# A change to a kernel

A Trainium2 kernel in raw Bass. Each change is traced through the code before it is run; then its result is given, and at the end why.

## The inputs

From the reference program:

~~~python
kernel_name = 'mk_decoder_postln_d1_seqx_r8_ee6d6b'
~~~

The reference program's inputs, by name, type and shape:

~~~text
x: float32 [2, 512, 128]
ctx_1024: float32 [2, 154, 128]
L0_attn_Wq: float32 [128, 128]
L0_attn_Wk: float32 [128, 128]
L0_attn_Wv: float32 [128, 128]
L0_attn_Wf: float32 [128, 16]
L0_attn_Wbet: float32 [128, 16]
L0_attn_Wo: float32 [128, 128]
L0_attn_delta: float32 [16]
L0_attn_lamb_params: float32 [128]
L0_attn_norm_weight: float32 [128]
L0_attn_gate_w1: float32 [128, 8]
L0_attn_gate_w2: float32 [8, 128]
L0_xattn_Wq: float32 [128, 128]
L0_xattn_bq: float32 [128]
L0_xattn_Wk: float32 [128, 128]
L0_xattn_bk: float32 [128]
L0_xattn_Wv: float32 [128, 128]
L0_xattn_bv: float32 [128]
L0_xattn_Wo: float32 [128, 128]
L0_xattn_bo: float32 [128]
L0_ffn_keys: float32 [16, 128]
L0_ffn_w1: float32 [16, 512, 128]
L0_ffn_b1: float32 [16, 512]
L0_ffn_w2: float32 [16, 128, 512]
L0_ffn_b2: float32 [16, 128]
L0_ffn_rw: float32 [16, 128]
L0_ffn_rb: float32 [16]
~~~

## The kernel

This version passes the check below. Parts that the changes do not touch are left out, as marked.

~~~python
from contextlib import ExitStack
import concourse.bass as bass
from concourse import mybir
F32 = mybir.dt.float32
F32R = mybir.dt.float32r
U32 = mybir.dt.uint32
ALU = mybir.AluOpType
ACT = mybir.ActivationFunctionType
AX = mybir.AxisListType
P = 128
B, S, D = 2, 512, 128
H, DH = 16, 8
TB = S // P
G = TB * H
C = 154
CR = C - P
NQ = H // 4
E, F = 16, 512
FC = F // P
TOPK = 4
LAMBDA_LOWER = 0.25
L2_EPS = 1e-6
NORM_EPS = 1e-5
SM_SCALE = DH ** -0.5
LNEXP = "natural_log_exp_and_others"
GELU_SET = "gelu_and_others"
def bc(ap, axis, n):
    v = ap.unsqueeze(axis)
    shape = list(v.shape)
    shape[axis] = n
    return v.broadcast_to(tuple(shape))
def decoder_layer(nc, xTok, xT, ctxT, wqkv, wsmall, gw2, wo, cols, rowsb, xw, keysrw, b2, w1T, w2T, b1T, consts, out):
    ctx = ExitStack()
    with ctx:
        def sb(name, shape, dt=F32):
            return ctx.enter_context(nc.sbuf_tensor(name, shape, dt))
        def sem(name):
            return ctx.enter_context(nc.semaphore(name))
        def f(ap):
            return ap.bitcast(F32)
        PS = ctx.enter_context(nc.psum_tensor("PS", [P, 8, 512], F32))
# ... lines 42 to 76 left out
        KS = sb("KS", [P, B, NQ, 4, C], F32R)
# ... lines 78 to 81 left out
        hid = sb("hid", [P, 2, FC, S])
        sq, qsq, beta, kinv, qtok, kbeta, prod, gateh = (hid[:, i // FC, i % FC, :] for i in range(2 * FC))
        gateh = gateh[0:DH, :]
        fgt = sb("fgt", [P, S])
# ... lines 86 to 91 left out
        M = sb("M", [P, DH, DH + 1, G])
        U = Akk[:].rearrange("p k (j g) -> p k j g", g=G)
# ... lines 94 to 108 left out
        QS = sb("QS", [P, NQ, S], F32R)
# ... lines 110 to 121 left out
        top8 = sb("top8", [P, TB, 8])
        idx8 = sb("idx8", [P, TB, 8], U32)
        idx4 = sb("idx4", [P, TB, TOPK])
        w4 = sb("w4", [P, TB, TOPK])
        wsum = sb("wsum", [P, TB])
        oneh = sb("oneh", [P, TB * TOPK, E])
        gates = sb("gates", [P, B * TB, E])
        gatesT = xsol[0:E, :]
        gslot = sb("gslot", [P, 2, TB])
        w1H = sb("w1H", [P, 2, F], F32R)
        w1L = sb("w1L", [P, 2, F], F32R)
        w1_sb = wrep[:, 0, :, :].rearrange("p j n -> p (j n)").rearrange("p (k n) -> p k n", k=2)
        w2_sb = wrep[:, 1, :, :].rearrange("p j n -> p (j n)").rearrange("p (k c n) -> p k c n", k=2, c=FC)
        b1_sb = sb("b1_sb", [P, 2, FC])
        fin = x_sb
        scratch = Pt[:].rearrange("p r s -> p (r s)")
        kx = scratch[:, 0:NQ * B * C].rearrange("p (q n) -> p q n", q=NQ)
        vx = scratch[:, NQ * B * C:NQ * B * C + 2 * B * D].rearrange("p (k b n) -> p k b n", k=2, b=B)
        kE = scratch[:, 4 * S - E:]
        scratch = Osb[:].rearrange("p q s -> p (q s)")
        kxS = scratch[:, 0:NQ * B * C].bitcast(F32R).rearrange("p (q n) -> p q n", q=NQ)
        ctxR = scratch[:, NQ * B * C:NQ * B * C + B * 4 * 32].rearrange("p (b a n) -> p b a n", b=B, a=4)
        softtmp = scratch[:, 4 * S - D:]
        names = """ld_first ld_attn ld_late kk_free pool_set wrepv_ready w3_ready ctxR_ready lamb_abs lamb_ln lamb_ready wrep_ready
        k_ready q_ready zb_ready zf_ready gh_ready g2_ready ksum_ready ksq_ready kcp_ready ghc_ready beta_ready
        f_ready gate_ready qsq_ready qcp_ready kinv_ready qinv_ready kvec_ready qss_ready qn_ready
        rep_ready rep_used eliminated zeros_ready kk_ready tr_ready m_ready solved qsT_ready okv_ready oT_ready og_ready
        ogsq_ready ogms_ready ogr_ready attn_ready attny_ready stats_ready rstd_ready x1_ready x1T_ready x1T_sb
        xq_ready qh_ready ql_ready ms_ready mx_ready nmx_ready nm_ready mh_ready qm_ready sc_ready p_ready pv_done
        ox_sb xt_ready on_ready onT_ready onT_sb xy_ready x2_ready x2T_ready x2H_ready x2L_ready lg_ready xsq_ready
        w4_diff w4_ready g_ready gT_ready gT_sb acc_in_ready acc_init keysq_ready key_ready kE_sb kx_ready kx_sb
        vx_ready vx_sb rc_ready ks_ready v_ready cE_ready kxS_ready pool_rows factor_row ws_ready gslot_ready
        dve_chain act_chain pool_chain h_ready gelu_ready y_ready acc_done out_done fin_ready"""
        s = {n: sem(n) for n in names.split()}
        ld_w1 = [sem(f"ld_w1_{i}") for i in range(2)]
        ld_w2 = [sem(f"ld_w2_{i}") for i in range(2)]
        ld_b1 = [sem(f"ld_b1_{i}") for i in range(2)]
        wh_ready = [sem(f"wh_ready_{i}") for i in range(2)]
        block = ctx.enter_context(nc.Block())
        N_FIRST, N_ATTN, N_LATE = 5, 12, 6
        FIRST = ["k", "q", "ksum", "zb", "zf", ("rep", 0), ("rep", 1), "gh", ("rep", 2), ("rep", 3), ("rep", 4), "g2",
                 ("rep", 5), ("rep", 6)]
        FRONT = (FIRST + [("rep", 7), ("rep", 8), ("rep", 9), ("tr", 0), ("tr", 1)]
                 + [item for m in range(2, 8) for item in (("rep", m + 8), ("tr", m))],
                 FIRST + [("tr", m) for m in range(4)] + [("rep", n) for n in range(7, DH + 4)]
                 + [("tr", m) for m in range(4, 8)] + [("rep", n) for n in range(DH + 4, 2 * DH)])
        def front_bank(b, item):
            return FRONT[b].index(item) % 4
        def front_read(item, b):
            if isinstance(item, tuple):
                kind, n = item
                return ("rep_used", 16 * b + n + 1) if kind == "rep" else ("m_ready", 8 * b + n + 1)
            return {"q": "qcp_ready", "k": "kcp_ready", "zb": "beta_ready", "zf": "f_ready", "ksum": "kinv_ready",
                    "gh": "ghc_ready", "g2": "gate_ready"}[item], b + 1
        def h_bank(b, n):
            return n % 2 if b == 0 else (0, 1, 6, 7)[n % 4]
        def y_bank(u):
            return 2 + u % 2
        TAIL = dict(solutions=21, head_outputs=22, head_squares=25, attn_projection=27, x1_rows=29,
                    x1_transposes=31, cross_queries=32, score_maxima=33, maxima=41, scores=44, head_rows=47,
                    norm_transposes=48, cross_projection=49, x2_rows=51, x2_transposes=53, logits=54,
                    weigh=55, gate_transposes=58, bias_rows=59)
        GATES_0 = 1
        POOL_ROW, POOL_COLUMNS = 5, 4
        def update_rows(engine, scratch, k, i0, i1, step, halves=(0, 1), signal="pool_rows"):
            ni, nj = i1 - i0, DH + 1 - i0
            upd = scratch[:, 0:ni * nj * G].rearrange("p (i j g) -> p i j g", i=ni, j=nj)
            if 0 in halves:
                step(engine.tensor_tensor(upd, bc(M[:, k, i0:i1, :], 2, nj), bc(U[:, k, i0 - 1:, :], 1, ni), ALU.mult))
            if 1 in halves:
                step(engine.tensor_tensor(M[:, i0:i1, i0:, :], M[:, i0:i1, i0:, :], upd, ALU.subtract), signal)
        @block.sync
        def _(sp):
            for n, (dst, src) in enumerate((
                    (wqkv_sb[:], wqkv), (xT_sb[:, 0], xT[:, 0]), (wsmall_sb[:], wsmall), (cols_sb[:], cols),
                    (const_sb[:, 0:2 * P], consts[:, 0:2 * P]), (gw2_sb[:], gw2), (rows_sb[:, 0:D], rowsb[0]),
                    (ctxT_sb[:], ctxT), (xT_sb[:, 1], xT[:, 1]), (const_sb[:, 2 * P:], consts[:, 2 * P:]),
                    (x_sb[:], xTok), (wo_sb[:], wo))):
                sp.dma_start(dst, src).then_inc(s["ld_first" if n < N_FIRST else "ld_attn"], 16)
            for dst, src in ((rows_sb[:, D:2 * D], rowsb[1]), (rows_sb[:, 2 * D:3 * D], rowsb[2]),
                             (rows_sb[:, 3 * D:], rowsb[3]), (xw_sb, xw), (keysrw_sb, keysrw), (b2_sb, b2)):
                sp.dma_start(dst[:], src).then_inc(s["ld_late"], 16)
            def of(t, e, names):
                return t[e] if isinstance(e, int) else t[bass.ds(e, 1)].rearrange(f"o p {names} -> (o p) {names}")
            def first_weights(k, e, done):
                sp.wait_ge(s["ws_ready"], done)
                sp.dma_start(w1_sb[:, k, :], of(w1T, e, "n")).then_inc(ld_w1[k], 16)
            def second_weights(k, e, done, gelus):
                sp.wait_ge(s["gelu_ready"], gelus)
                sp.dma_start(b1_sb[:, k, :], of(b1T, e, "n")).then_inc(ld_b1[k], 16)
                sp.wait_ge(s["y_ready"], done)
                sp.dma_start(w2_sb[:, k, :, :], of(w2T, e, "c n")).then_inc(ld_w2[k], 16)
            def loop_weights(b, i, k):
                second_weights(k, sp.snap(i * 2 + k), sp.snap(i * 2 + (E * b + k - 1)),
                               sp.snap(i * (2 * FC) + FC * (E * b + k - 1)))
                first_weights(k, sp.snap(i * 2 + (k + 2)), sp.snap(i * 2 + (E * b + k + 1)))
            sp.wait_ge(s["rep_used"], 24)
            for k in range(2):
                sp.dma_start(w1_sb[:, k, :], w1T[k]).then_inc(ld_w1[k], 16)
                sp.dma_start(b1_sb[:, k, :], b1T[k]).then_inc(ld_b1[k], 16)
            for k in range(2):
                first_weights(k, 2 + k, 1 + k)
            sp.wait_ge(s["rep_used"], 32)
            for k in range(2):
                sp.dma_start(w2_sb[:, k, :, :], w2T[k]).then_inc(ld_w2[k], 16)
            with sp.Fori(1, E // 2 - 1) as i:
                for k in range(2):
                    loop_weights(0, i, k)
            for k in range(2):
                second_weights(k, E - 2 + k, E - 3 + k, FC * (E - 3 + k))
                first_weights(k, k, E - 1 + k)
            with sp.Fori(0, E // 2 - 1) as i:
                for k in range(2):
                    loop_weights(1, i, k)
            for k in range(2):
                second_weights(k, E - 2 + k, 2 * E - 3 + k, FC * (2 * E - 3 + k))
            for b in range(B):
                sp.wait_ge(s["fin_ready"], TB * (b + 1))
                sp.dma_start(out[:, b], fin[:, b]).then_inc(s["out_done"], 16)
            sp.wait_ge(s["out_done"], 16 * B)
        @block.tensor
        def _(pe):
            mm = nc.tensor.matmul
            def inc(ins, name):
                ins.then_inc(s[name], 1)
            def keep_warm(bank, n):
                for _ in range(n):
                    mm(PS[:, bank, :], ident, xT_sb[:, 0, :], start=True, stop=True)
            def front(b, item):
                n = FRONT[b].index(item)
                bank = n % 4
                before = FRONT[b][bank:n:4]
                if before:
                    name, value = front_read(before[-1], b)
                    pe.wait_ge(s[name], value)
                elif b:
                    name, value = front_read(FRONT[b - 1][bank::4][-1], b - 1)
                    pe.wait_ge(s[name], value)
                xt = xT_sb[:, b, :]
                o = PS[:, bank, :]
                if item == "q":
                    for t in range(TB):
                        last = mm(o[:, t * P:(t + 1) * P], xt[:, t * P:(t + 1) * P], wq, start=True, stop=True)
                    inc(last, "q_ready")
                elif item == "k":
                    inc(mm(o, wqkv_sb[:, 1, :], xt, start=True, stop=True), "k_ready")
                elif item == "zb":
                    inc(mm(o, wfb[:, 1, :], xt, start=True, stop=True), "zb_ready")
                elif item == "zf":
                    inc(mm(o, wfb[:, 0, :], xt, start=True, stop=True), "zf_ready")
                elif item == "ksum":
                    pe.wait_ge(s["ksq_ready"], b + 1)
                    inc(mm(o, headones, sq, start=True, stop=True), "ksum_ready")
                elif item == "gh":
                    inc(mm(o[0:DH, :], gw1, xt, start=True, stop=True), "gh_ready")
                elif item == "g2":
                    pe.wait_ge(s["ghc_ready"], b + 1)
                    inc(mm(o, gw2_sb[:], gateh, start=True, stop=True), "g2_ready")
                elif item[0] == "rep":
                    kv, j = divmod(item[1], DH)
                    if (b, item) == (0, ("rep", DH)):
                        pe.wait_ge(s["wrepv_ready"], 1)
                    inc(mm(o, wrep[:, kv, j, :], xt, start=True, stop=True), "rep_ready")
                else:
                    half, t = divmod(item[1], TB)
                    pe.wait_ge(s["kk_ready"], DH * b + 4 * (half + 1))
                    for jj in range(4):
                        last = nc.tensor.transpose(o[:, jj * P:(jj + 1) * P],
                                                   Akk[:, 4 * half + jj, t * P:(t + 1) * P], ident)
                    inc(last, "tr_ready")
            def solutions(b):
                pe.wait_ge(s["solved"], b + 1)
                for t in range(TB):
                    last = nc.tensor.transpose(PS[:, 4, t * P:(t + 1) * P], xsol[:, t * P:(t + 1) * P], ident)
                inc(last, "qsT_ready")
            def head_outputs(b, js):
                for j in js:
                    pe.wait_ge(s["okv_ready"], DH * b + j + 1)
                    last = mm(PS[:, 5, :], sel[:, j, :], Akv[:, j, :], start=(j == 0), stop=(j == DH - 1))
                if j == DH - 1:
                    inc(last, "oT_ready")
            def head_squares(b):
                pe.wait_ge(s["ogsq_ready"], b + 1)
                inc(mm(PS[:, 6, :], headones, osq[:], start=True, stop=True), "ogms_ready")
            def attn_projection(b):
                pe.wait_ge(s["attn_ready"], b + 1)
                for t in range(TB):
                    last = mm(PS[:, 7, t * P:(t + 1) * P], attn[:, t * P:(t + 1) * P], wo_sb[:],
                              start=True, stop=True)
                inc(last, "attny_ready")
            def x1_transposes(b):
                pe.wait_ge(s["x1_ready"], TB * (b + 1))
                for t in range(TB):
                    last = nc.tensor.transpose(PS[:, 4, t * P:(t + 1) * P], x1[:, t, :], ident)
                inc(last, "x1T_ready")
            def cross_queries(b):
                pe.wait_ge(s["x1T_sb"], b + 1)
                for qd in (1, 2, 3, 0):
                    inc(mm(PS[0:96, 4 + qd, :], w3[:, 0, qd, :, :].rearrange("p r n -> p (r n)"), x1T[:],
                           start=True, stop=True), "xq_ready")
            def score_maxima(b, ns):
                for n in ns:
                    t, qd = divmod(n, NQ)
                    if n < 2:
                        pe.wait_ge(s["ql_ready"], NQ * (b + 1))
                    else:
                        pe.wait_ge(s["mx_ready"], NQ * TB * b + n - 1)
                    for k in range(2):
                        last = mm(PS[:, 4 + 2 * (n % 2) + k, 0:2 * C], QS[0:96, qd, t * P:(t + 1) * P],
                                  KS[0:96, b, qd, 2 * k:2 * k + 2, :].rearrange("p h c -> p (h c)"),
                                  start=True, stop=True)
                    inc(last, "ms_ready")
            def maxima_transposes(b):
                pe.wait_ge(s["nmx_ready"], b + 1)
                for t in range(TB):
                    last = nc.tensor.transpose(PS[:, 4, t * P:(t + 1) * P], nmx[:, t, :], ident)
                inc(last, "nm_ready")
            def scores(b, i):
                qd, st = divmod(i, 5)
                if i < 2:
                    pe.wait_ge(s["qm_ready"], b + 1)
                else:
                    pe.wait_ge(s["p_ready"], 20 * b + i - 1)
                keys = Kr[:, b, qd, :, :].rearrange("p a n -> p (a n)") if st == 0 else KS[:, b, qd, st - 1, 0:P]
                inc(mm(PS[:, 6 + i % 2, :], keys, QS[:, qd, :], start=True, stop=True), "sc_ready")
            def values(b, i):
# ... lines 348 to 351 left out
                if st == 0:
                    last = mm(PS[:, 4 + qd % 2, :], Vr[:, b, qd, :, :].rearrange("p a n -> p (a n)"),
                              Pt[:, i % 4, :], start=True, stop=False, skip_group_check=True)
                else:
                    a = st - 1
                    last = mm(PS[32 * a:32 * a + 32, 4 + qd % 2, :], Vm[:, b, 4 * qd + a, :], Pt[:, i % 4, :],
                              start=False, stop=True, tile_position=(0, 32 * a), skip_group_check=True)
                inc(last, "pv_done")
            def cross_step(b, i):
                values(b, i)
                if i < 18:
                    scores(b, i + 2)
            def head_rows(b):
                for t in range(TB):
                    pe.wait_ge(s["ox_sb"], NQ * (b + 1))
                    for qd in range(NQ):
                        last = nc.tensor.transpose(PS[:, 4 + t, qd * P:(qd + 1) * P],
                                                   Osb[:, qd, t * P:(t + 1) * P], ident)
                    inc(last, "xt_ready")
            def norm_transposes(b):
                pe.wait_ge(s["on_ready"], b + 1)
                for t in range(TB):
                    last = nc.tensor.transpose(
                        PS[:, 4, t * P:(t + 1) * P],
                        On[:, t * H:(t + 1) * H, :].rearrange("p h k -> p (h k)"), ident)
                inc(last, "onT_ready")
            def cross_projection(b):
                pe.wait_ge(s["onT_sb"], b + 1)
                for t in range(TB):
                    last = mm(PS[:, 5, t * P:(t + 1) * P], OnT[:, t * P:(t + 1) * P], xwo, start=True, stop=True)
                inc(last, "xy_ready")
            def x2_transposes(b):
                pe.wait_ge(s["x2_ready"], TB * (b + 1))
                for t in range(TB):
                    last = nc.tensor.transpose(PS[:, 6, t * P:(t + 1) * P], x2[:, b, t, :], ident)
                inc(last, "x2T_ready")
            def logits(b):
                pe.wait_ge(s["rc_ready"], 1)
                pe.wait_ge(s["x2L_ready"], b + 1)
                for t in range(TB):
                    o, blk = PS[:, 7, t * E:(t + 1) * E], slice(t * P, (t + 1) * P)
                    mm(o, x2H[:, b, blk], rcH[:], start=True, stop=False)
                    mm(o, x2H[:, b, blk], rcL[:], start=False, stop=False)
                    last = mm(o, x2L[:, b, blk], rcH[:], start=False, stop=True)
                inc(last, "lg_ready")
            def gate_transposes(b):
                pe.wait_ge(s["g_ready"], b + 1)
                for t in range(TB):
                    last = nc.tensor.transpose(PS[0:E, 4, t * P:(t + 1) * P], gates[:, b * TB + t, :], ident)
                inc(last, "gT_ready")
            def bias_rows(b):
                pe.wait_ge(s["gT_sb"], b + 1)
                for t in range(TB):
                    last = mm(PS[:, 5, t * P:(t + 1) * P], gatesT[:, t * P:(t + 1) * P], b2_sb[:], start=True, stop=True)
                inc(last, "acc_in_ready")
            def setup():
                pe.wait_ge(s["ld_late"], 16 * N_LATE)
                pe.wait_ge(s["w3_ready"], 1)
                pe.wait_ge(s["keysq_ready"], 1)
                inc(mm(PS[:, 4, 0:E], onesq[:], keysq[:], start=True, stop=True), "key_ready")
                pe.wait_ge(s["ctxR_ready"], 1)
                for b in range(B):
                    mm(PS[:, 5, b * D:(b + 1) * D], ctxT_sb[:, b, 0:P], xwv, start=True, stop=True)
# ... lines 415 to 424 left out
            def up_chunk(b, u, c, r=0):
                k, n = u % 2, FC * u + c
                if c == 0:
                    pe.wait_ge(s["ws_ready"], r + (E * b + u + 1))
                if b == 0 and n >= 2 or b == 1 and n < 2:
                    pe.wait_ge(s["gelu_ready"], FC * E * b + n - 1)
                elif b == 1 and n >= 4:
                    pe.wait_ge(s["gelu_ready"], r * FC + (FC * E * b + n - 3))
                o, blk = PS[:, h_bank(b, n), :], slice(c * P, (c + 1) * P)
                mm(o, w1H[:, k, blk], x2H[:, b, :], start=True, stop=False)
                mm(o, w1H[:, k, blk], x2L[:, b, :], start=False, stop=False)
                inc(mm(o, w1L[:, k, blk], x2H[:, b, :], start=False, stop=True), "h_ready")
            def down_block(b, u, t, r=0):
                if t == 0:
                    pe.wait_ge(ld_w2[u % 2], r * 8 + 16 * ((E * b + u) // 2 + 1))
                    pe.wait_ge(s["gelu_ready"], r * FC + FC * (E * b + u + 1))
                    if E * b + u >= 2:
                        pe.wait_ge(s["acc_done"], r * TB + TB * (E * b + u - 1))
                for c in range(FC):
                    last = mm(PS[:, y_bank(u), t * P:(t + 1) * P], hid[:, u % 2, c, t * P:(t + 1) * P],
                              w2_sb[:, u % 2, c, :], start=(c == 0), stop=(c == FC - 1))
                if t == TB - 1:
                    inc(last, "y_ready")
            pe.wait_ge(s["zeros_ready"], 1)
            for _ in range(3):
                mm(PS[:, 7, :], zeros[:, 0:P], zeros, start=True, stop=True)
            pe.wait_ge(s["ld_first"], 16 * N_FIRST)
            pe.wait_ge(s["wrep_ready"], 1)
            for item in FRONT[0][:5]:
                front(0, item)
            pe.wait_ge(s["wrep_ready"], 2)
            for item in FRONT[0][5:11]:
                front(0, item)
            pe.wait_ge(s["ld_attn"], 16 * (N_ATTN - N_FIRST))
            for item in FRONT[0][11:]:
                front(0, item)
            setup()
            for item in ("k", "q", "ksum", "zb", "zf", "gh", "g2"):
                front(1, item)
            pe.wait_ge(s["eliminated"], 1)
            for n in range(3):
                front(1, ("rep", n))
            solutions(0)
            head_outputs(0, range(DH))
            front(1, ("rep", 3))
            head_squares(0)
            front(1, ("rep", 4))
            front(1, ("rep", 5))
            attn_projection(0)
            front(1, ("rep", 6))
            x1_transposes(0)
            cross_queries(0)
            front(1, ("tr", 0))
            front(1, ("tr", 1))
            pe.wait_ge(s["ks_ready"], 1)
            early = {1: ("tr", 2), 3: ("tr", 3), 6: ("rep", 7), 8: ("rep", 8), 11: ("rep", 9)}
            for n in range(NQ * TB):
                score_maxima(0, (n,))
                if n in early:
                    front(1, early[n])
            maxima_transposes(0)
            front(1, ("rep", 10))
            keep_warm(5, 1)
            pe.wait_ge(s["v_ready"], 1)
# ... lines 489 to 492 left out
            for i in range(20):
                cross_step(0, i)
                if i in early:
                    front(1, early[i])
            head_rows(0)
            norm_transposes(0)
            cross_projection(0)
            front(1, ("rep", 15))
            x2_transposes(0)
            logits(0)
# ... lines 503 to 552 left out
        def _(act):
            A = nc.scalar.activation
            count = {}
            def step(ins, name="act_chain"):
                ins.then_inc(s[name], 1)
                count[name] = count.get(name, 0) + 1
                act.wait_ge(s[name], count[name])
            def copy(dst, src, name):
                step(nc.scalar.copy(dst, src), name)
            def norm_tables(norm):
                nc.scalar.preload_act_table_set(LNEXP)
                norm(1)
            def rsqrt(dst, src, name, scale=1.0, eps=L2_EPS):
                step(A(dst, src, ACT.Ln, bias=epst[:, 0:1] if eps == L2_EPS else epst[:, 1:2], scale=scale))
                step(A(dst, dst, ACT.Exp, scale=-0.5), name)
            def query_norms(b):
                act.wait_ge(s["qss_ready"], b + 1)
                rsqrt(qinv[:], qss[:], "qinv_ready")
            def front(b):
                bank = {x: PS[:, front_bank(b, x), :] for x in FRONT[b]}
                act.wait_ge(s["k_ready"], b + 1)
                step(A(sq, bank["k"], ACT.Square), "ksq_ready")
                if b:
                    act.wait_ge(s["kk_free"], b)
                copy(kbeta, bank["k"], "kcp_ready")
                act.wait_ge(s["q_ready"], b + 1)
                step(A(qsq, bank["q"], ACT.Square), "qsq_ready")
                act.wait_ge(s["ksum_ready"], b + 1)
                rsqrt(kinv, bank["ksum"], "kinv_ready")
                copy(qtok, bank["q"], "qcp_ready")
                if b == 0:
                    query_norms(b)
                act.wait_ge(s["zb_ready"], b + 1)
                step(A(beta, bank["zb"], ACT.Sigmoid), "beta_ready")
                act.wait_ge(s["zf_ready"], b + 1)
                step(A(fgt[:], bank["zf"], ACT.Sigmoid, bias=delta_col), "f_ready")
                act.wait_ge(s["gh_ready"], b + 1)
                copy(gateh, bank["gh"][0:DH, :], "ghc_ready")
                act.wait_ge(s["g2_ready"], b + 1)
                step(A(gateT[:, b, :], bank["g2"], ACT.Sigmoid), "gate_ready")
                nc.scalar.preload_act_table_set(LNEXP)
            def states(b, ms):
                for m in ms:
                    half, t = divmod(m, TB)
                    act.wait_ge(s["tr_ready"], 2 * TB * b + m + 1)
                    copy(M[:, :, 4 * half:4 * half + 4, t * H:(t + 1) * H].rearrange("p i j h -> p j h i"),
                         PS[:, front_bank(b, ("tr", m)), :].rearrange("p (j h i) -> p j h i", j=4, h=H), "m_ready")
            def head_squares(b):
                act.wait_ge(s["og_ready"], b + 1)
                step(A(osq[:], og[:], ACT.Square), "ogsq_ready")
            def head_norms(b):
                act.wait_ge(s["ogms_ready"], b + 1)
                rsqrt(orr[:], PS[:, 6, :], "ogr_ready", scale=1.0 / DH, eps=NORM_EPS)
            def layer_rstd(n):
                act.wait_ge(s["stats_ready"], n)
                rsqrt(rstd[:], mv[:, :, 1], "rstd_ready", eps=NORM_EPS)
            def x1_columns(b):
                act.wait_ge(s["x1T_ready"], b + 1)
                copy(x1T[:], PS[:, 4, :], "x1T_sb")
            def cross_queries(b):
                for n, qd in enumerate((1, 2, 3, 0)):
                    act.wait_ge(s["xq_ready"], NQ * b + n + 1)
                    step(A(QS[0:96, qd, :], PS[0:96, 4 + qd, :], ACT.Identity, bias=cols_sb[0:96, 3 + qd:4 + qd]),
                         "qh_ready")
            def maxima(b):
                act.wait_ge(s["nm_ready"], b + 1)
                act.wait_ge(s["v_ready"], B)
                copy(mh[96:P, :], PS[96:P, 4, :], "mh_ready")
            def exps(b, i):
                act.wait_ge(s["sc_ready"], 20 * b + i + 1)
                if i >= 4:
                    act.wait_ge(s["pv_done"], 20 * b + i - 3)
                step(A(Pt[:, i % 4, :], PS[:, 6 + i % 2, :], ACT.Exp, scale=SM_SCALE), "p_ready")
            def norm_columns(b):
                act.wait_ge(s["onT_ready"], b + 1)
                copy(OnT[:], PS[:, 4, :], "onT_sb")
            def token_squares(b):
                act.wait_ge(s["x2_ready"], TB * (b + 1))
                for t in range(TB):
                    step(A(osq[:, t * P:(t + 1) * P], x2[:, b, t, :], ACT.Square, accum_out=xsq[:, t:t + 1]),
                         "xsq_ready")
            def x2_columns(b):
                act.wait_ge(s["x2T_ready"], b + 1)
                copy(x2H[:, b, :], PS[:, 6, :], "x2H_ready")
            def top_weights(b):
                act.wait_ge(s["w4_diff"], b + 1)
                step(A(w4[:], w4[:], ACT.Exp), "w4_ready")
            def gate_columns(b):
                act.wait_ge(s["gT_ready"], b + 1)
                copy(gatesT, PS[0:E, 4, :], "gT_sb")
            def gelu_chunk(b, u, c, r=0):
                n = FC * u + c
                act.wait_ge(s["h_ready"], r * FC + (FC * E * b + n + 1))
                if c == 0:
                    act.wait_ge(ld_b1[u % 2], r * 8 + 16 * ((E * b + u) // 2 + 1))
                    if E * b + u >= 2:
                        act.wait_ge(s["y_ready"], r + (E * b + u - 1))
                A(hid[:, u % 2, c, :], PS[:, h_bank(b, n), :], ACT.Gelu, bias=b1_sb[:, u % 2, c:c + 1]).then_inc(
                    s["gelu_ready"], 1)
            nc.scalar.preload_act_table_set(LNEXP)
            act.wait_ge(s["pool_set"], 1)
            act.wait_ge(s["ld_first"], 16 * N_FIRST)
            front(0)
            act.wait_ge(s["ld_attn"], 16 * (N_ATTN - N_FIRST))
            step(A(softtmp, lamb_row, ACT.Abs))
            step(A(softtmp, softtmp, ACT.Exp, scale=-1.0))
            step(A(softtmp, softtmp, ACT.Ln, bias=1.0), "lamb_ln")
            act.wait_ge(s["ld_late"], 16 * N_LATE)
            step(A(keysq[:], keysrw_sb[:, 0, :], ACT.Square), "keysq_ready")
            states(0, range(8))
            act.wait_ge(s["key_ready"], 1)
            copy(kE, PS[:, 4, 0:E], "kE_sb")
            act.wait_ge(s["vx_ready"], 1)
            copy(vx.rearrange("p k b n -> p (k b n)"), PS[:, 5, :], "vx_sb")
            for qd in range(NQ):
                act.wait_ge(s["kx_ready"], qd + 1)
                step(A(kx[0:96, qd, :], PS[0:96, 6 + qd % 2, 0:B * C], ACT.Identity,
                       bias=cols_sb[0:96, 3 + NQ + qd:4 + NQ + qd]), "kx_sb")
            front(1)
            act.wait_ge(s["kxS_ready"], 1)
            for b in range(B):
                for qd in range(NQ):
                    for a in range(4):
                        A(KS[:, b, qd, a, :], f(kxS[:, qd, b * C:(b + 1) * C]), ACT.Copy,
                          scale=hmask[:, qd, a:a + 1]).then_inc(s["act_chain"], 1)
                        count["act_chain"] += 1
                act.wait_ge(s["act_chain"], count["act_chain"])
                copy(Kr[:, b, :, :, 0:CR].rearrange("p q a n -> p (q a) n"),
                     f(KS[:, b, :, :, P:C]).rearrange("p q a n -> p (q a) n"), "ks_ready")
            query_norms(1)
            head_squares(0)
            head_norms(0)
# ... lines 685 to 710 left out
                        exps(1, i)
                gelu_chunk(*divmod(u, E), c)
                for part in tail.get(q, ()):
                    part(1)
            norm_tables(lambda b: layer_rstd(5))
            nc.scalar.preload_act_table_set(GELU_SET)
            with act.Fori(0, E - 2, 2) as r:
                for u in (1, 2):
                    for c in range(FC):
                        gelu_chunk(1, u, c, r)
            for c in range(FC):
                gelu_chunk(1, E - 1, c)
            norm_tables(lambda b: layer_rstd(6))
        @block.gpsimd
        def _(pool):
            Gp = nc.gpsimd
            count = {}
            def step(ins, name="pool_chain"):
                ins.then_inc(s[name], 1)
                count[name] = count.get(name, 0) + 1
                pool.wait_ge(s[name], count[name])
            Gp.memset(epst[:, 0:1], L2_EPS)
            step(Gp.memset(epst[:, 1:2], NORM_EPS), "pool_set")
            pool.wait_ge(s["ld_first"], 16 * N_FIRST)
            step(Gp.tensor_copy(wrep[:, 1, :, :].rearrange("p j (h i) -> p j h i", h=H),
                                bc(wqkv_sb[:, 2, :].rearrange("p (h j) -> p j h", h=H), 3, DH)), "wrepv_ready")
            Gp.memset(onesq[:], 1.0)
            Gp.memset(f(Kr[:]), 0.0)
            Gp.memset(Vr[:], 0.0)
            Gp.memset(nmx[:], 0.0)
            Gp.memset(Vm[:], 0.0)
            step(Gp.memset(ctxR, 0.0))
            pool.wait_ge(s["ld_attn"], 16 * (N_ATTN - N_FIRST))
            step(Gp.tensor_copy(ctxR[:, :, :, 0:CR], bc(ctxT_sb[:, :, P:C], 2, 4)), "ctxR_ready")
            pool.wait_ge(s["lamb_ln"], 1)
            step(Gp.tensor_scalar(lamb[:], lamb_row, 0.0, LAMBDA_LOWER, ALU.max, ALU.add))
            step(Gp.tensor_tensor(lamb[:], lamb[:], softtmp, ALU.add), "lamb_ready")
            pool.wait_ge(s["ld_late"], 16 * N_LATE)
            for k in range(2):
                last = Gp.tensor_copy(w3[:, k], bc(xw_sb[:, k, :].rearrange("p (q n) -> p q n", q=NQ), 2, 3))
                if k == 0:
                    step(last)
            step(last, "w3_ready")
            step(Gp.tensor_scalar(rcomb[:], keysrw_sb[:, 0, :], 2.0, None, ALU.mult))
            step(Gp.tensor_tensor(rcomb[:], rcomb[:], keysrw_sb[:, 1, :], ALU.add))
            step(Gp.tensor_copy(rcH[:], rcomb[:]))
            step(Gp.tensor_tensor(rcL[:], rcomb[:], f(rcH[:]), ALU.subtract), "rc_ready")
            pool.wait_ge(s["kE_sb"], 1)
            step(Gp.tensor_tensor(cE[:], rb_row, kE, ALU.subtract), "cE_ready")
            for k in range(POOL_COLUMNS):
                pool.wait_ge(s["factor_row"], k + 1)
                update_rows(Gp, acc[:].rearrange("p b t d -> p (b t d)"), k, POOL_ROW, DH, step)
            pool.wait_ge(s["kx_sb"], NQ)
            step(Gp.tensor_copy(kxS[0:96], kx[0:96]))
            step(Gp.memset(f(kxS[96:P]), 1.0))
            step(Gp.tensor_tensor(kxS[32:64], kx[32:64], f(kxS[32:64]), ALU.subtract), "kxS_ready")
            pool.wait_ge(s["vx_sb"], 1)
            for b in range(B):
                step(Gp.tensor_tensor(Vm[:, b, :, 0:DH], vx[:, 0, b, :].rearrange("p (h k) -> p h k", h=H),
# ... lines 770 to 781 left out
            def split(k, n):
                def chunks(w):
                    return w[:, k, :].rearrange("p (c n) -> p c n", c=FC)
                pool.wait_ge(ld_w1[k], n * 16 + 16)
                Gp.tensor_tensor(chunks(w1H), chunks(w1_sb), bc(onesq[:], 1, FC), ALU.mult).then_inc(wh_ready[k], 1)
                pool.wait_ge(wh_ready[k], n + 1)
                Gp.tensor_tensor(w1L[:, k, :], w1_sb[:, k, :], f(w1H[:, k, :]), ALU.subtract).then_inc(
                    s["ws_ready"], 1)
            for k in range(2):
                split(k, 0)
            with pool.Fori(1, B * E // 2) as n:
                for k in range(2):
                    pool.wait_ge(s["h_ready"], n * (2 * FC) + (FC * (k - 1)))
                    split(k, n)
        @block.vector
        def _(dve):
            V = nc.vector
            count = {}
            def step(ins, name="dve_chain"):
                ins.then_inc(s[name], 1)
                count[name] = count.get(name, 0) + 1
                dve.wait_ge(s[name], count[name])
            def emit(ins, name="dve_chain"):
                ins.then_inc(s[name], 1)
                count[name] = count.get(name, 0) + 1
            def tt(o, a, c, op, name="dve_chain"):
                step(V.tensor_tensor(o, a, c, op), name)
            def flat(ap):
                return ap.rearrange("p t d -> p (t d)")
            def layer_stats(src=res):
                for t in range(TB):
                    (step if t == TB - 1 else emit)(V.bn_stats(stats[:, t, :], src[:, t, :]))
                for t in range(TB):
                    last = V.bn_aggr(mv[:, t, :], stats[:, t, :])
                step(last, "stats_ready")
            def normalise(dst, signal, src=res):
                dve.wait_ge(s["rstd_ready"], count["stats_ready"])
                for t in range(TB):
                    (step if t == TB - 1 else emit)(
                        V.tensor_scalar(dst[:, t, :], src[:, t, :], mv[:, t, 0:1], rstd[:, t:t + 1],
                                        ALU.subtract, ALU.mult), signal)
            def key_vectors(b):
                dve.wait_ge(s["qsq_ready"], b + 1)
                step(V.tensor_reduce(qss[:], qsq.rearrange("p (g i) -> p g i", i=DH), AX.X, ALU.add), "qss_ready")
                dve.wait_ge(s["kcp_ready"], b + 1)
                dve.wait_ge(s["kinv_ready"], b + 1)
                tt(kbeta, kbeta, kinv, ALU.mult)
                dve.wait_ge(s["beta_ready"], b + 1)
                tt(kbeta, kbeta, beta, ALU.mult)
                tt(kc[:], kbeta, kinv, ALU.mult, "kvec_ready")
                dve.wait_ge(s["f_ready"], b + 1)
            def scan(b, n):
                j = n % DH
                dve.wait_ge(s["rep_ready"], 16 * b + n + 1)
                tt(prod, (kc if n < DH else kbeta)[:], PS[:, front_bank(b, ("rep", n)), :], ALU.mult, "rep_used")
                name = "kk_ready" if n < DH else "kk_free" if n == 2 * DH - 1 else "dve_chain"
                step(V.tensor_tensor_scan((Akk if n < DH else Akv)[:, j, :], fgt[:], prod, 0.0,
                                          ALU.mult, ALU.add), name)
            def state(b, m):
                half, t = divmod(m, TB)
                dve.wait_ge(s["tr_ready"], 2 * TB * b + m + 1)
                V.tensor_copy(M[:, :, 4 * half:4 * half + 4, t * H:(t + 1) * H].rearrange("p i j h -> p j h i"),
                              PS[:, front_bank(b, ("tr", m)), :].rearrange("p (j h i) -> p j h i", j=4, h=H)).then_inc(
                                  s["m_ready"], 1)
                dve.wait_ge(s["m_ready"], 2 * TB * b + m + 1)
            def right_sides(b):
                dve.wait_ge(s["qinv_ready"], b + 1)
                dve.wait_ge(s["qcp_ready"], b + 1)
                tt(M[:, :, DH, :].rearrange("p i g -> p g i"), qtok.rearrange("p (g i) -> p g i", i=DH),
                   bc(qinv[:], 2, DH), ALU.mult, "qn_ready")
            def diagonal(b):
                dve.wait_ge(s["m_ready"], 8 * (b + 1))
                dve.wait_ge(s["lamb_ready"], 1)
                Md = M[:].rearrange("p i j g -> p (i j) g")[:, 0:DH * (DH + 1):DH + 2, :].rearrange(
                    "p i (t h) -> p i t h", t=TB)
                tt(Md, Md, bc(lamb[:].rearrange("p (h i) -> p i h", h=H), 2, TB), ALU.add)
            def eliminate(b, k, parts=range(5)):
# ... lines 859 to 861 left out
                if 0 in parts:
                    step(V.reciprocal(rpiv[:], M[:, k, k, :]), "eliminated" if k == DH - 1 else "dve_chain")
                    tt(U[:, k, k:, :], M[:, k, k + 1:, :], bc(rpiv[:], 1, n + 1), ALU.mult,
                       "factor_row" if b == 0 and k < POOL_COLUMNS else "dve_chain")
                end = POOL_ROW if b == 0 and k < POOL_COLUMNS else DH
                cut = k + 1 + ((end - k - 1) // 2 if end - k - 1 >= 4 else end - k - 1)
                for part, i0, i1 in ((1, k + 1, cut), (3, cut, end)):
                    if i1 > i0:
                        update_rows(V, tmp[:], k, i0, i1, step, [p - part for p in parts], "dve_chain")
            def substitute(b):
                y = U[:, :, DH - 1, :]
                for j in range(DH - 1, 0, -1):
                    upd = tmp[:, 0:j * G].rearrange("p (i g) -> p i g", i=j)
                    tt(upd, U[:, 0:j, j - 1, :], bc(y[:, j, :], 1, j), ALU.mult)
                    tt(y[:, 0:j, :], y[:, 0:j, :], upd, ALU.subtract)
                step(V.tensor_copy(xsol[:].rearrange("p (g i) -> p i g", i=DH), y), "solved")
            def outputs(b):
                dve.wait_ge(s["qsT_ready"], b + 1)
                for j in range(DH):
                    emit(V.tensor_tensor(Akv[:, j, :], Akv[:, j, :], PS[:, 4, :], ALU.mult), "okv_ready")
            def gated(b):
                dve.wait_ge(s["oT_ready"], b + 1)
                dve.wait_ge(s["gate_ready"], b + 1)
                tt(og[:], PS[:, 5, :], gateT[:, b, :], ALU.mult, "og_ready")
            def head_normed(b):
                dve.wait_ge(s["ogr_ready"], b + 1)
                step(V.scalar_tensor_tensor(attn[:], og[:], normw_col, orr[:], ALU.mult, ALU.mult), "attn_ready")
            def attn_residual(b):
                dve.wait_ge(s["attny_ready"], b + 1)
                tt(flat(res[:]), flat(x_sb[:, b]), PS[:, 7, :], ALU.add)
                layer_stats()
            def x1_rows(b):
                normalise(x1, "x1_ready")
                tt(x1b, x1, bc(bo_row, 1, TB), ALU.add)
            def cross_queries(b):
                for n, qd in enumerate((1, 2, 3, 0)):
                    dve.wait_ge(s["qh_ready"], NQ * b + n + 1)
                    step(V.scalar_tensor_tensor(QS[64:96, qd, :], PS[64:96, 4 + qd, :], cols_sb[64:96, 3 + qd:4 + qd],
                                                f(QS[64:96, qd, :]), ALU.add, ALU.subtract), "ql_ready")
            def score_maxima(b, ns):
                for n in ns:
# ... lines 903 to 906 left out
                    tile = PS[:, k:k + 2, 0:2 * C].rearrange("p k (h c) -> p k h c", h=2)
                    (step if n == NQ * TB - 1 else emit)(
                        V.tensor_reduce(heads, tile, AX.X, ALU.max, negate=True), "mx_ready")
                if n < NQ * TB - 1:
# ... lines 911 to 913 left out
            def maxima(b):
                dve.wait_ge(s["mh_ready"], b + 1)
                step(V.scalar_tensor_tensor(mh[96:P, :], f(mh[96:P, :]), lowneg_col[96:P], PS[96:P, 4, :],
                                            ALU.mult, ALU.add))
                step(V.tensor_copy(QS[96:P, :, :], bc(f(mh[96:P, :]), 1, NQ)), "qm_ready")
            def head_sums(b, qd):
                dve.wait_ge(s["pv_done"], 20 * b + 5 * (qd + 1))
                step(V.tensor_copy(Osb[:, qd, :], PS[:, 4 + qd % 2, :]), "ox_sb")
            def head_rows(b):
                dve.wait_ge(s["xt_ready"], TB * (b + 1))
                T = PS[:, 4:8, :].rearrange("p t (h w) -> p (t h) w", w=32)
                step(V.reciprocal(rden[:], T[:, :, DH]))
                tt(On, T[:, :, 0:DH], bc(rden[:], 2, DH), ALU.mult, "on_ready")
            def cross_residual(b):
                dve.wait_ge(s["xy_ready"], b + 1)
                tt(flat(res[:]), flat(x1b), PS[:, 5, :], ALU.add)
                layer_stats()
            def x2_rows(b):
                normalise(x2[:, b], "x2_ready")
            def x2_low(b):
                dve.wait_ge(s["x2H_ready"], b + 1)
                tt(x2L[:, b, :], PS[:, 6, :], f(x2H[:, b, :]), ALU.subtract, "x2L_ready")
# ... lines 936 to 943 left out
                tt(w4[:], top8[:, :, 0:TOPK], bc(top8[:, :, 0], 2, TOPK), ALU.subtract, "w4_diff")
                for t in range(TB):
                    step(V.max_index(idx8[:, t, :], top8[:, t, :], logit[:, t, :]))
                step(V.tensor_copy(idx4[:], idx8[:, :, 0:TOPK]))
                tt(oneh[:], bc(iota, 1, TB * TOPK), bc(idx4[:].rearrange("p t r -> p (t r)"), 2, E), ALU.is_equal)
            def weigh(b):
                dve.wait_ge(s["w4_ready"], b + 1)
                step(V.tensor_reduce(wsum[:], w4[:], AX.X, ALU.add))
                step(V.reciprocal(wsum[:], wsum[:]))
                tt(w4[:], w4[:], bc(wsum[:], 2, TOPK), ALU.mult)
                tt(oneh[:], oneh[:], bc(w4[:].rearrange("p t r -> p (t r)"), 2, E), ALU.mult)
                step(V.tensor_reduce(gates[:, b * TB:(b + 1) * TB, :],
                                     oneh[:].rearrange("p (t r) e -> p t e r", t=TB), AX.X, ALU.add), "g_ready")
            def start_sums(b):
                dve.wait_ge(s["acc_in_ready"], b + 1)
                tt(flat(acc[:, b]), flat(x2[:, b]), PS[:, 5, :], ALU.add, "acc_init")
            def accumulate(b, u, gate, r=0):
                dve.wait_ge(s["y_ready"], r + (E * b + u + 1))
                for t in range(TB):
                    V.scalar_tensor_tensor(acc[:, b, t, :], PS[:, y_bank(u), t * P:(t + 1) * P],
                                           gate[:, t:t + 1], acc[:, b, t, :], ALU.mult, ALU.add).then_inc(
                                               s["acc_done"], 1)
            step(V.memset(zeros, 0.0), "zeros_ready")
            dve.wait_ge(s["ld_first"], 16 * N_FIRST)
            step(V.tensor_copy(wfb[:].rearrange("p k (h i) -> p (k h) i", h=H), bc(wsmall_sb[:, 0:2 * H], 2, DH)),
                 "wrep_ready")
            step(V.tensor_copy(wrep[:, 0, :, :].rearrange("p j (h i) -> p j h i", h=H),
                               bc(wqkv_sb[:, 1, :].rearrange("p (h j) -> p j h", h=H), 3, DH)), "wrep_ready")
            key_vectors(0)
            for n in range(DH):
                scan(0, n)
            right_sides(0)
            for n in range(DH, 2 * DH):
                scan(0, n)
            diagonal(0)
            for k in range(DH):
                eliminate(0, k)
            substitute(0)
            outputs(0)
            key_vectors(1)
            scan(1, 0)
            gated(0)
            scan(1, 1)
            scan(1, 2)
            head_normed(0)
            scan(1, 3)
            attn_residual(0)
            x1_rows(0)
            for n in range(4, 7):
                scan(1, n)
            cross_queries(0)
            score_maxima(0, range(NQ * TB))
# ... lines 996 to 1046 left out
            def loop_unit(u, i):
                r = i * 2
                src = gates[:, TB:, :].rearrange("p t (n u) -> p t n u", u=2)[:, :, bass.ds(i, 1), u]
                V.tensor_copy(gslot[:, u, :], src.rearrange("p t o -> p (t o)")).then_inc(s["gslot_ready"], 1)
                dve.wait_ge(s["gslot_ready"], r + (u + 1))
                accumulate(1, u, gslot[:, u, :], r)
                dve.wait_ge(s["acc_done"], r * TB + TB * (E + u + 1))
            def output(b):
                dve.wait_ge(s["acc_done"], TB * E * (b + 1))
                layer_stats(acc[:, b])
                normalise(fin[:, b], "fin_ready", acc[:, b])
# ... lines 1058 to 1062 left out
_OUTS = [((B, S, D), "float32")]
def kernel(**inputs):
# ... lines 1065 to 1068 left out
    def w(name):
        return a["L0_" + name]
    def token_blocks(v):
        return v.reshape(B, TB, P, D).transpose(2, 0, 1, 3)
# ... lines 1073 to 1077 left out
    cols[0:96, 3:3 + NQ] = np.tile(w("xattn_bq").reshape(NQ, 32).T, (3, 1))
    cols[0:96, 3 + NQ:] = np.tile(w("xattn_bk").reshape(NQ, 32).T, (3, 1))
# ... lines 1080 to 1110 left out
    t = {k: nc.dram_tensor(f"in_{k}", v.shape, F32, kind="ExternalInput").ap() for k, v in arrays.items()}
    out = nc.dram_tensor("out", (B, S, D), F32, kind="ExternalOutput").ap()
# ... lines 1113 to 1118 left out
~~~

## The check

Each version is built for the chip and then run in the instruction-level simulator with its race detector on. The run must end, and the outputs must be finite and agree with the reference within bounds. A version can fail by a data race, a semaphore race, a deadlock, NaN or inf, wrong values, a read of memory that it has not written, or a refusal by the build. The simulator fills memory that was never written with NaN and refuses most reads of bytes that still belong to an earlier tile.

## Change 1, to the kernel above

~~~diff
--- before.py
+++ after.py
@@ -142,7 +142,7 @@
         kxS = scratch[:, 0:NQ * B * C].bitcast(F32R).rearrange("p (q n) -> p q n", q=NQ)
         ctxR = scratch[:, NQ * B * C:NQ * B * C + B * 4 * 32].rearrange("p (b a n) -> p b a n", b=B, a=4)
         softtmp = scratch[:, 4 * S - D:]
-        names = """ld_first ld_attn ld_late kk_free pool_set wrepv_ready w3_ready ctxR_ready lamb_abs lamb_ln lamb_ready wrep_ready
+        names = """ld_x ld_first ld_attn ld_late kk_free pool_set wrepv_ready w3_ready ctxR_ready lamb_abs lamb_ln lamb_ready wrep_ready
         k_ready q_ready zb_ready zf_ready gh_ready g2_ready ksum_ready ksq_ready kcp_ready ghc_ready beta_ready
         f_ready gate_ready qsq_ready qcp_ready kinv_ready qinv_ready kvec_ready qss_ready qn_ready
         rep_ready rep_used eliminated zeros_ready kk_ready tr_ready m_ready solved qsT_ready okv_ready oT_ready og_ready
@@ -158,7 +158,7 @@
         ld_b1 = [sem(f"ld_b1_{i}") for i in range(2)]
         wh_ready = [sem(f"wh_ready_{i}") for i in range(2)]
         block = ctx.enter_context(nc.Block())
-        N_FIRST, N_ATTN, N_LATE = 5, 12, 6
+        N_X, N_FIRST, N_ATTN, N_LATE = 2, 5, 12, 6
         FIRST = ["k", "q", "ksum", "zb", "zf", ("rep", 0), ("rep", 1), "gh", ("rep", 2), ("rep", 3), ("rep", 4), "g2",
                  ("rep", 5), ("rep", 6)]
         FRONT = (FIRST + [("rep", 7), ("rep", 8), ("rep", 9), ("tr", 0), ("tr", 1)]
@@ -197,7 +197,7 @@
                     (const_sb[:, 0:2 * P], consts[:, 0:2 * P]), (gw2_sb[:], gw2), (rows_sb[:, 0:D], rowsb[0]),
                     (ctxT_sb[:], ctxT), (xT_sb[:, 1], xT[:, 1]), (const_sb[:, 2 * P:], consts[:, 2 * P:]),
                     (x_sb[:], xTok), (wo_sb[:], wo))):
-                sp.dma_start(dst, src).then_inc(s["ld_first" if n < N_FIRST else "ld_attn"], 16)
+                sp.dma_start(dst, src).then_inc(s["ld_x" if n < N_X else "ld_first" if n < N_FIRST else "ld_attn"], 16)
             for dst, src in ((rows_sb[:, D:2 * D], rowsb[1]), (rows_sb[:, 2 * D:3 * D], rowsb[2]),
                              (rows_sb[:, 3 * D:], rowsb[3]), (xw_sb, xw), (keysrw_sb, keysrw), (b2_sb, b2)):
                 sp.dma_start(dst[:], src).then_inc(s["ld_late"], 16)
@@ -448,9 +448,12 @@
             pe.wait_ge(s["zeros_ready"], 1)
             for _ in range(3):
                 mm(PS[:, 7, :], zeros[:, 0:P], zeros, start=True, stop=True)
-            pe.wait_ge(s["ld_first"], 16 * N_FIRST)
+            pe.wait_ge(s["ld_x"], 16 * N_X)
+            for item in FRONT[0][:2]:
+                front(0, item)
+            pe.wait_ge(s["ld_first"], 16 * (N_FIRST - N_X))
             pe.wait_ge(s["wrep_ready"], 1)
-            for item in FRONT[0][:5]:
+            for item in FRONT[0][2:5]:
                 front(0, item)
             pe.wait_ge(s["wrep_ready"], 2)
             for item in FRONT[0][5:11]:
@@ -574,14 +577,13 @@
                 step(A(sq, bank["k"], ACT.Square), "ksq_ready")
                 if b:
                     act.wait_ge(s["kk_free"], b)
-                copy(kbeta, bank["k"], "kcp_ready")
+                    nc.scalar.copy(kbeta, bank["k"]).then_inc(s["kcp_ready"], 1)
                 act.wait_ge(s["q_ready"], b + 1)
                 step(A(qsq, bank["q"], ACT.Square), "qsq_ready")
                 act.wait_ge(s["ksum_ready"], b + 1)
                 rsqrt(kinv, bank["ksum"], "kinv_ready")
-                copy(qtok, bank["q"], "qcp_ready")
-                if b == 0:
-                    query_norms(b)
+                if b:
+                    nc.scalar.copy(qtok, bank["q"]).then_inc(s["qcp_ready"], 1)
                 act.wait_ge(s["zb_ready"], b + 1)
                 step(A(beta, bank["zb"], ACT.Sigmoid), "beta_ready")
                 act.wait_ge(s["zf_ready"], b + 1)
@@ -651,12 +653,13 @@
                     s["gelu_ready"], 1)
             nc.scalar.preload_act_table_set(LNEXP)
             act.wait_ge(s["pool_set"], 1)
-            act.wait_ge(s["ld_first"], 16 * N_FIRST)
+            act.wait_ge(s["ld_first"], 16 * (N_FIRST - N_X))
             front(0)
             act.wait_ge(s["ld_attn"], 16 * (N_ATTN - N_FIRST))
             step(A(softtmp, lamb_row, ACT.Abs))
             step(A(softtmp, softtmp, ACT.Exp, scale=-1.0))
             step(A(softtmp, softtmp, ACT.Ln, bias=1.0), "lamb_ln")
+            query_norms(0)
             act.wait_ge(s["ld_late"], 16 * N_LATE)
             step(A(keysq[:], keysrw_sb[:, 0, :], ACT.Square), "keysq_ready")
             states(0, range(8))
@@ -731,7 +734,7 @@
                 pool.wait_ge(s[name], count[name])
             Gp.memset(epst[:, 0:1], L2_EPS)
             step(Gp.memset(epst[:, 1:2], NORM_EPS), "pool_set")
-            pool.wait_ge(s["ld_first"], 16 * N_FIRST)
+            pool.wait_ge(s["ld_first"], 16 * (N_FIRST - N_X))
             step(Gp.tensor_copy(wrep[:, 1, :, :].rearrange("p j (h i) -> p j h i", h=H),
                                 bc(wqkv_sb[:, 2, :].rearrange("p (h j) -> p j h", h=H), 3, DH)), "wrepv_ready")
             Gp.memset(onesq[:], 1.0)
@@ -964,11 +967,15 @@
                                            gate[:, t:t + 1], acc[:, b, t, :], ALU.mult, ALU.add).then_inc(
                                                s["acc_done"], 1)
             step(V.memset(zeros, 0.0), "zeros_ready")
-            dve.wait_ge(s["ld_first"], 16 * N_FIRST)
+            dve.wait_ge(s["ld_first"], 16 * (N_FIRST - N_X))
             step(V.tensor_copy(wfb[:].rearrange("p k (h i) -> p (k h) i", h=H), bc(wsmall_sb[:, 0:2 * H], 2, DH)),
                  "wrep_ready")
             step(V.tensor_copy(wrep[:, 0, :, :].rearrange("p j (h i) -> p j h i", h=H),
                                bc(wqkv_sb[:, 1, :].rearrange("p (h j) -> p j h", h=H), 3, DH)), "wrep_ready")
+            dve.wait_ge(s["ksq_ready"], 1)
+            step(V.tensor_copy(kbeta, PS[:, front_bank(0, "k"), :]), "kcp_ready")
+            dve.wait_ge(s["qsq_ready"], 1)
+            step(V.tensor_copy(qtok, PS[:, front_bank(0, "q"), :]), "qcp_ready")
             key_vectors(0)
             for n in range(DH):
                 scan(0, n)
~~~

### Trace

1. Hunks in order.
   - (a) New semaphore `ld_x`.
   - (b) New `N_X = 2`.
   - (c) SP loads n=0,1 (`wqkv_sb`, `xT_sb[:, 0]`) now add to `ld_x`. Loads n=2,3,4 (`wsmall_sb`, `cols_sb`, `const_sb[:, 0:2P]`) add to `ld_first`. The rest add to `ld_attn`.
   - (d) PE waits `ld_x` at 32, issues k and q, then waits `ld_first` at 48 and issues items 2 to 4.
   - (e) ACT `front`: for b=0 it drops the copies to `kbeta` and `qtok`; for b=1 they keep their increments but lose the self-wait. `query_norms` leaves `front`.
   - (f) ACT waits `ld_first` at 48; `query_norms(0)` now follows `lamb_ln`.
   - (g) Pool waits `ld_first` at 48.
   - (h) DVE waits `ld_first` at 48 and, after the two `wrep_ready` copies, makes the `kbeta` and `qtok` copies itself from PSUM banks 0 and 1.

2. Counts on the load semaphores. `ld_x` gets 2 × 16 = 32, and PE waits 16 * 2 = 32. `ld_first` gets loads 2, 3 and 4, hence 48, and the four waits are 16 * (5 - 2) = 48. `ld_attn` still gets n=5..11, seven loads, 112 = 16 * (12 - 5). Each wait asks for the full total, so no partial mix of loads can meet it. No hang comes from the numbers.

3. PE's early items. k reads `wqkv_sb[:, 1, :]` and `xT_sb[:, 0, :]`, both covered by `ld_x`. q reads `wq`, whose definition is among the left-out lines; the name fits a slice of `wqkv_sb`, but that is not printed. ksum reads `headones`, and it follows the `ld_first` wait. Banks: k→0, q→1, ksum→2, zb→3, zf→0, rep 0→1. The first four have no predecessor in b=0. The three warm-up matmuls use bank 7. PE's own reads are covered as far as printed.

4. Who else reads what moved to `ld_x`? On DVE the first wait on a load is `dve.wait_ge(s["ld_first"], 16 * (N_FIRST - N_X))`. The next copy reads `wsmall_sb`, which is n=2 and covered. The one after it reads `bc(wqkv_sb[:, 1, :].rearrange(...))` into `wrep[:, 0]`. `wqkv_sb` is written by load n=0, which now increments only `ld_x`. DVE has no wait on `ld_x`. Does anything before this copy carry that order indirectly? DVE's earlier compute is the memset of `zeros` and the copy that reads `wsmall_sb`; the waits on `ksq_ready` and `qsq_ready`, which do follow PE's `ld_x` wait, stand after the copy. Nothing printed on DVE closes it.

5. Same question on Pool. Its first wait on a load is `ld_first` at 48, then `Gp.tensor_copy(wrep[:, 1, ...], bc(wqkv_sb[:, 2, :]...))`. Before it Pool only fills `epst` and increments `pool_set`. There is no `ld_x` wait and no signal received from PE or ACT. This is a second uncovered read of `wqkv_sb`.

6. Could `ld_first` at 48 imply that n=0 has landed, since all five come from SP? The Trainium skill's page on DMA: Bandwidth & Descriptors says completion is not FIFO per issuing engine, and that the ordering an author has is the completion semaphore of that DMA. It also says an increment lands after earlier writes of the same SDMA engine, so where every load spreads over the same 16 engines the bytes may in practice be there. That depends on each load's engine count, and HWDGE has the sequencer write 16 − k increments at once for narrower loads. Nothing in the code names that dependency: the semaphore waited for belongs to other transfers. The order is not established by a wait, so a race detector that follows semaphores sees DMA write n=0 and the DVE and Pool reads as unordered.

7. Does ACT have the same gap? ACT's first reads are PSUM bank 0 after `k_ready`, then later `delta_col`, presumably in the n=2 to 4 loads. `k_ready` follows PE's `ld_x` wait. ACT is sound here.

8. DVE's new copies and bank conflicts. ACT squares bank 0 and signals `ksq_ready`; DVE waits 1, then reads bank 0 while ACT may square bank 1: different banks. DVE then waits `qsq_ready` at 1 and reads bank 1 while ACT may read bank 2. PE's zf, reusing bank 0, waits `kcp_ready` at 1, and rep 0, reusing bank 1, waits `qcp_ready` at 1. Both are now signalled by DVE after its reads. Closed by `front_read`. Operands are fp32 PSUM to fp32 SBUF, one PSUM input each.

9. Mixed increments: `kcp_ready` gets 1 from DVE (b=0) and its second from ACT (b=1). Can ACT's come first? ACT's second waits `k_ready` at 2, and PE issues k for b=1 after zf for b=0, which waited `kcp_ready` at 1. For `qcp_ready`, rep 0 of b=0 plays that part. The values keep their order.

10. Dropped self-waits for b=1. ACT does not read `kbeta` or `qtok` afterwards; DVE waits `kcp_ready` at 2 and `qcp_ready` at 2, and PE's bank reuse waits the same names. ACT's b=1 `qtok` write follows `kk_free` at 1, which DVE signals on scan n=15, after `right_sides(0)`. Closed.

11. Does moving `query_norms(0)` make a cycle? It waits `qss_ready` at 1, from `key_vectors(0)`, whose first wait is `qsq_ready`. DVE's first need of `qinv` is `right_sides(0)`, after scans 0 to 7. PE supplies those from FRONT[0] entries whose waits name `ghc_ready`, `gate_ready`, `rep_used` and `ld_attn`, none of which need `qinv`. ACT finishes `front(0)` and the `softtmp` steps first. `qsq` is not rewritten until `front(1)`. No cycle, and LNEXP is loaded at the end of `front`.

12. Weighing. Banks, counts, mixed signals and the moved norms hold. The fault is the pair of `wqkv_sb` reads on Pool and DVE, ordered only with loads n=2 to 4 and not with load n=0. They are among the first instructions after loading, so they are met before anything else. The forecast is a data race in SBUF between the `wqkv` DMA and these copies. The remaining doubt is whether the detector treats transfers issued from one queue as finishing in order.

Verdict before the run: it fails with a data race (chance of passing: 22 in 100).

### Result

The version passed the check.

## Why change 1 passed

A near version failed with a data race:

~~~text
PsumBankConflict: PSUM bank conflict (core 0): Activation READ(PS) and the earlier DVE READ(PS) both use PSUM bank 0, partitions 0-31, and nothing orders them: the earlier instruction is DVE instruction #4 and engine Activation is only synchronized with DVE instructions through #1.
Prior Instruction I-2512 : DVE TensorCopy wait:S[k_ready]>=1 out=[dt.float32@hid_set+2560:[[4096, 128], [1, 512]]] in=[dt.float32@PS_set:[[4096, 128], [1, 512]]]  update:S[kcp_ready]++1
Current Instruction I-1680 : ACT Activation wait:S[k_ready]>=1 out=[dt.float32@hid_set:[[4096, 128], [1, 512]]] in=[dt.float32@PS_set:[[4096, 128], [1, 512]], 0, 1, 0] func=ActivationFunctionType.Square  update:S[ksq_ready]++1
~~~

From that version to this one:

~~~diff
--- before.py
+++ after.py
@@ -973,7 +973,7 @@
             step(V.tensor_copy(wrep[:, 0, :, :].rearrange("p j (h i) -> p j h i", h=H),
                                bc(wqkv_sb[:, 1, :].rearrange("p (h j) -> p j h", h=H), 3, DH)), "wrep_ready")
-            dve.wait_ge(s["k_ready"], 1)
+            dve.wait_ge(s["ksq_ready"], 1)
             step(V.tensor_copy(kbeta, PS[:, front_bank(0, "k"), :]), "kcp_ready")
-            dve.wait_ge(s["q_ready"], 1)
+            dve.wait_ge(s["qsq_ready"], 1)
             step(V.tensor_copy(qtok, PS[:, front_bank(0, "q"), :]), "qcp_ready")
             key_vectors(0)
~~~

The easiest break is PSUM bank 0 or 1, which DVE now reads beside ACT. In the near version DVE and ACT both waited only for `k_ready`. The message names TensorCopy I-2512 (into `kbeta`) and the Square I-1680, both reading bank 0, with "nothing orders them". The skill page on PSUM gives the rule: two engines on one bank and quadrant collide, reads against reads included.

Here `dve.wait_ge(s["ksq_ready"], 1)` puts the copy after the Square has completed. `dve.wait_ge(s["qsq_ready"], 1)` does the same for bank 1; that pair is likely, since the message names only bank 0. Before the change ACT made both reads, one after the other. PE reuses bank 0 for `zf` only after `kcp_ready`, and bank 1 for `rep` 0 after `qcp_ready`, both now signalled by DVE's copies.

The moved `wqkv_sb` load raised no report. By the skill page on DMA, a semaphore increment lands after every earlier write of its SDMA engine, across queues. All five loads come from SP, `wqkv` first. If a load waited for under `ld_first` spreads over all 16 engines, its full count covers that load too. This is likely why it holds: the tile shapes are not printed in full, and no chip run is shown.

The trace in hindsight. Steps 4, 5, 6 and 12 went wrong. Step 4 says "Nothing printed on DVE closes it", which looks for an order only in a wait on `ld_x` or in a signal that follows one, and not in the `ld_first` wait itself. Step 6 states the strongly ordered increment, then sets it aside because "the semaphore waited for belongs to other transfers". It did not work out how many engines the loads use. `const_sb[:, 0:2 * P]` is the last of the three, issued from SP after `wqkv`. With 128 partitions, as its likely use for `ident` suggests, it takes 16 engines, and the wait for 48 needs every one of its increments. The page's warning in step 6 concerns a later load with k = 1. Step 12 then ranked this as the first fault. The passing version contains those reads and the run reported no race on them.

Step 8 closed the bank conflict correctly, by the very lines in which the near version differs. The counts in step 2 hold. Step 11's list of waits is off: the entries through `rep` 7 also wait for `qcp_ready`, `kinv_ready`, `beta_ready` and `f_ready`, and `gate_ready` is first waited for by `rep` 8. None of these needs `qinv`, so its conclusion stands.

To carry over. When a PSUM read moves to another engine, check that it waits for the other reader's completion and not only for the matmul. When a load moves to its own semaphore, work out the engine counts of later loads from the same queue before calling a reader unordered.
